# A change to a kernel

A Trainium2 kernel in Tile for eight cores. Each change is traced through the code before it is run; then its result is given, and at the end why.

## The inputs

From the reference program:

~~~python
kernel_name = 'mk_adj_resnorm_d2_adj_r2_9f2fad'
~~~

The reference program's inputs, by name, type and shape, before any split over the cores:

~~~text
x: bfloat16 [64, 128, 128]
adj: bfloat16 [64, 128, 128]
L0_gnn_W1: bfloat16 [128, 64]
L0_gnn_b1: bfloat16 [128]
L0_gnn_W2: bfloat16 [128, 128]
L0_gnn_b2: bfloat16 [128]
L0_gnn_Wa: bfloat16 [128, 128]
L0_gnn_Wd1: bfloat16 [128, 128]
L0_gnn_bd1: bfloat16 [128]
L0_gnn_Wd2: bfloat16 [128, 128]
L0_gnn_bd2: bfloat16 [128]
L1_gnn_weight: bfloat16 [128, 128]
L1_gnn_bias: bfloat16 [128]
~~~

## The kernel

This version passes the check below. Lines that stand in the diff are not repeated here, as marked.

~~~python
import math
from contextlib import ExitStack
from concourse import mybir, bass
F32 = mybir.dt.float32
BF = mybir.dt.bfloat16
AF = mybir.ActivationFunctionType
OP = mybir.AluOpType
ET = mybir.EngineType
LN2 = math.log(2.0)
# ... lines 10 to 16 stand in the diff
def kernel(tc, ins, outs):
    nc = tc.nc
    out = outs[0]
    with ExitStack() as st:
        cst = st.enter_context(tc.sbuf_pool(name="cst", bufs=1))
        wk = st.enter_context(tc.sbuf_pool(name="wk", bufs=3))
        pbig = st.enter_context(tc.psum_pool(name="pbig", bufs=3))
        py = st.enter_context(tc.psum_pool(name="py", bufs=1))
        st.enter_context(tc.manual_schedule(engines={ET.PE, ET.Activation, ET.DVE, ET.Pool}))
# ... lines 26 to 31 stand in the diff
            V.tensor_copy(out=o, in_=i)
        def acopy(o, i):
# ... lines 34 to 40 stand in the diff
        wd2n = con([128, 128], BF, "wd2n")
        WL = con([128, 128], BF, "WL")
        b1 = con([128, 1], BF, "b1")
        bd1 = con([128, 1], BF, "bd1")
        b2r = con([128, 128], BF, "b2r")
        bd2r = con([128, 128], BF, "bd2r")
        blr = con([128, 128], BF, "blr")
# ... lines 48 to 68 stand in the diff
        vcopy(idd[:], ident[:].unsqueeze(2).to_broadcast([128, 128, 2]))
        tri = con([128, 128], BF, "tri")
        P.affine_select(out=tri[:], in_=ones[:], compare_op=OP.is_gt, fill=0.0, base=0, pattern=[[1, 128]], channel_multiplier=-1)
        gi = con([128, 1], mybir.dt.int32, "gi")
        for h in range(2):
            P.iota(gi[64 * h:64 * h + 64, :], pattern=[[0, 1]], base=0, channel_multiplier=1)
        gb = con([128, 1], F32, "gb")
        V.tensor_scalar(out=gb[:], in0=gi[:], scalar1=-math.sqrt(0.5), scalar2=None, op0=OP.mult)
        gscale = math.sqrt(0.5) * 63.0 / 5.0
        iop = con([128, 2, 32], F32, "iop")
        P.memset(iop[:], -5.0)
        for h in range(2):
            P.iota(iop[:, h, 16 * h:16 * h + 16], pattern=[[1, 16]], base=1, channel_multiplier=0, allow_small_or_imprecise_dtypes=True)
        pid32 = con([128, 1], F32, "pid32")
        for h in range(4):
            P.iota(pid32[32 * h:32 * h + 32, :], pattern=[[0, 1]], base=0, channel_multiplier=1, allow_small_or_imprecise_dtypes=True)
        mhalf = con([128, NB], F32, "mhalf")
        P.memset(mhalf[:], -0.5)
        par = con([128, 2], F32, "par")
        V.tensor_scalar(out=par[:, 0:1], in0=pid32[:], scalar1=15.5, scalar2=None, op0=OP.is_lt)
        V.tensor_scalar(out=par[:, 1:2], in0=pid32[:], scalar1=15.5, scalar2=None, op0=OP.is_gt)
        NZ = con([128, NB, 128], BF, "NZ")
        AT2 = con([128, NB, 128, 2], BF, "AT2")
# ... lines 92 to 97 stand in the diff
            for k in range(4):
# ... lines 99 to 150 stand in the diff
        dis = con([128, NB], F32, "dis")
# ... lines 152 to 215 stand in the diff
            for hf in range(2):
                T.matmul(hp[:, 512 * hf:512 * hf + 512], lhsT=W1T[64 * hf:64 * hf + 64, :], rhs=g[64 * hf:64 * hf + 64, :], start=True, stop=True)
# ... lines 218 to 245 stand in the diff
            if b < NB:
                ymm(b, rb2[:, b, :], A2d[:, b, :, 0])
                for s in range(8):
                    ymm(b, m[:, s, :], Ss[0][:, s // 2, :, s % 2])
            else:
                for c in (0, 2, 1, 3):
                    if c % 2:
                        vcopy(fen[:, c // 2:c // 2 + 1], yT[c // 2][0:1, 0:1])
                    sl = slice(32 * c, 32 * c + 32)
                    for e in range(2):
                        for s in range(8):
                            ymm(2 * c + e, m[sl, s, :], Ss[e][sl, s // 2, :, s % 2])
                for c in range(2):
                    vcopy(fen[:, 2 + c:3 + c], yT[c][0:1, 0:1])
        yS = con([128, NB, 128], BF, "yS")
# ... lines 261 to 303 stand in the diff
            for k in range(n):
# ... lines 305 to 314 stand in the diff
                nm = wk.tile([128, 4], F32, name="nm")
                V.scalar_tensor_tensor(out=nm[:, 0:n], in0=mv[:, 0:n, 0], scalar=-1.0, in1=rs[:, 0:n], op0=OP.mult, op1=OP.mult)
            for k in range(n):
                if k in dve:
# ... lines 319 to 335 stand in the diff
            mv, rs = ln_stats(src, n)
# ... lines 337 to 346 stand in the diff
            for k in range(2):
                for g in range(2):
# ... lines 349 to 357 stand in the diff
            mv, rs = ln_stats(src2, n)
            yield
            ln_apply(src2, lambda k: mine[:, k // 2, k % 2, :], mv, rs, n, dve2)
            yield
# ... lines 362 to 418 stand in the diff
~~~

## The check

Each version is built for the chip and then run in the instruction-level simulator with its race detector on. The run must end, and the outputs must be finite and agree with the reference within bounds. A version can fail by a data race, a semaphore race, a deadlock, NaN or inf, wrong values, a read of memory that it has not written, or a refusal by the build. The simulator fills memory that was never written with NaN and refuses most reads of bytes that still belong to an earlier tile. Tile gives a tile its slot at its first write; tiles of one tag take their slots in the order in which the code first writes them, while other ready work may be reordered; a deadlock over slots is found when the kernel is built.

## Change 1, to the kernel above

~~~diff
--- before.py
+++ after.py
@@ -10,7 +10,8 @@
 NB = 8
 EPS = 1e-5
 ORDER = [0, 1, 2, 3, 8, 4, 5, 6, 7]
-POOL_S = {0, 2, 4, 5, 6}
+POOL_S = {0, 1, 2, 3, 4, 5, 6}
+ACT_EV = {1, 3, 5}
 def input_shard_spec():
     ax = ("core_a", "core_b", "hbm")
     return {"x": (ax, None, None), "adj": (ax, None, None)}
@@ -26,6 +27,8 @@
         V, A, P, T = nc.vector, nc.scalar, nc.gpsimd, nc.tensor
         def big(dt=F32, n=1024):
             return pbig.tile([128, n], dt, name="big", tag="big")
+        def bank(h, name, dt=F32):
+            return py.tile([128, 512 if dt == F32 else 1024], dt, name=name, tag=f"y{h}")
         def con(shape, dt, name):
             return cst.tile(shape, dt, name=name)
         def vcopy(o, i):
@@ -34,7 +37,7 @@
             A.activation(out=o, in_=i, func=AF.Copy)
         An = con([128, NB, 128], BF, "An")
         Xn = con([128, NB, 128], BF, "Xn")
-        w1n = con([128, 64], BF, "w1n")
+        w1d = con([128, 128], BF, "w1d")
         w2n = con([128, 128], BF, "w2n")
         wan = con([128, 128], BF, "wan")
         wd1n = con([128, 128], BF, "wd1n")
@@ -48,21 +51,25 @@
         S_, C_ = nc.sync.dma_start, nc.scalar.dma_start
         S_(out=An[:, 0:4, :], in_=ins["adj"][0:4].rearrange("b n m -> n b m"))
         C_(out=An[:, 4:8, :], in_=ins["adj"][4:8].rearrange("b n m -> n b m"))
+        S_(out=w1d[:, 0:64], in_=ins["L0_gnn_W1"][:, :])
+        C_(out=w2n[:], in_=ins["L0_gnn_W2"][:, :])
+        S_(out=wan[:], in_=ins["L0_gnn_Wa"][:, :])
+        C_(out=w1d[:, 64:128], in_=ins["L0_gnn_W1"][:, :])
         S_(out=Xn[:], in_=ins["x"][:, :, :].rearrange("b n m -> n b m"))
-        S_(out=wan[:], in_=ins["L0_gnn_Wa"][:, :])
-        S_(out=w1n[:], in_=ins["L0_gnn_W1"][:, :])
-        S_(out=w2n[:], in_=ins["L0_gnn_W2"][:, :])
-        S_(out=b2r[:], in_=ins["L0_gnn_b2"][:].partition_broadcast(128))
+        C_(out=b2r[:], in_=ins["L0_gnn_b2"][:].partition_broadcast(128))
         S_(out=b1[:], in_=ins["L0_gnn_b1"][:].unsqueeze(1))
         S_(out=wd1n[:], in_=ins["L0_gnn_Wd1"][:, :])
         S_(out=wd2n[:], in_=ins["L0_gnn_Wd2"][:, :])
+        S_(out=bd2r[:], in_=ins["L0_gnn_bd2"][:].partition_broadcast(128))
         S_(out=bd1[:], in_=ins["L0_gnn_bd1"][:].unsqueeze(1))
-        S_(out=bd2r[:], in_=ins["L0_gnn_bd2"][:].partition_broadcast(128))
         S_(out=WL[:], in_=ins["L1_gnn_weight"][:, :])
         S_(out=blr[:], in_=ins["L1_gnn_bias"][:].partition_broadcast(128))
         A.preload_act_table(AF.Derivative_Erf)
         ones = con([128, 128], BF, "ones")
         P.memset(ones[:], 1.0)
+        warm = bank(0, "warm")
+        for _ in range(22):
+            T.matmul(warm[:, 0:128], lhsT=ones[:], rhs=ones[:], start=True, stop=True)
         ident = con([128, 128], BF, "ident")
         P.affine_select(out=ident[:], in_=ones[:], compare_op=OP.is_equal, fill=0.0, base=0, pattern=[[-1, 128]], channel_multiplier=1)
         idd = con([128, 128, 2], BF, "idd")
@@ -92,6 +99,60 @@
         A2d = con([128, NB, 128, 2], BF, "A2d")
         vals = con([128, NB + 1, 8], BF, "vals")
         vcmp = con([128, NB + 1, 8], BF, "vcmp")
+        ov = con([128, NB], BF, "ov")
+        k1 = con([128, NB], F32, "k1")
+        Pm = con([128, NB, 32], BF, "Pm")
+        WT = con([128, 5, 128], BF, "WT")
+        W1T, W2T, WaT, Wd1T, Wd2T = (WT[:, k, :] for k in range(5))
+        XT = con([128, NB, 128], BF, "XT")
+        Wab = con([128, 128], BF, "Wab")
+        b2c = con([128, 128], BF, "b2c")
+        bd2c = con([128, 128], BF, "bd2c")
+        rf = con([128, NB + 1, 128], BF, "rf")
+        rb2 = con([128, NB, 128], BF, "rb2")
+        G = {}
+        def AT(b):
+            return AT2[:, b, :, 0]
+        def gauss_mm(grp):
+            ep = big()
+            for u, b in enumerate(grp):
+                for q in range(4):
+                    for hf in range(2):
+                        lhs = vals[:, b, 4 * hf + q:4 * hf + q + 1].to_broadcast([128, 64])
+                        T.matmul(ep[64 * hf:64 * hf + 64, 512 * u + 128 * q:512 * u + 128 * q + 128], lhsT=lhs, rhs=ident[:], start=True, stop=True)
+            return ep
+        def gauss_act(grp, ep):
+            n = len(grp)
+            g = con([128, 2, 512], BF, f"g{grp[0]}")
+            A.activation(out=g[:, 0:n, :], in_=ep[:, 0:512 * n].rearrange("p (u n) -> p u n", u=n), func=AF.Derivative_Erf, bias=gb[:], scale=gscale)
+            for u, b in enumerate(grp):
+                G[b] = g[:, u, :]
+        def gauss(grp):
+            gauss_act(grp, gauss_mm(grp))
+        def mkcmp(lo, hi):
+            n = hi - lo
+            eq = wk.tile([128, NB, 7], BF, name="eq")
+            vcopy(vcmp[:, lo:hi, 0:1], vals[:, lo:hi, 0:1])
+            V.tensor_tensor(out=eq[:, 0:n, :], in0=vals[:, lo:hi, 1:8], in1=vals[:, lo:hi, 0:7], op=OP.is_equal)
+            V.scalar_tensor_tensor(out=vcmp[:, lo:hi, 1:8], in0=eq[:, 0:n, :], scalar=-1e30, in1=vals[:, lo:hi, 1:8], op0=OP.mult, op1=OP.add)
+        Em, St, Ht, Mt = {}, {}, {}, {}
+        def st_e(b):
+            E = wk.tile([128, 4, 128, 2], BF, name="Em", bufs=5)
+            src = AT2[:, b] if b < NB else Rc2[:]
+            V.tensor_tensor(out=E[:], in0=src.unsqueeze(1).to_broadcast([128, 4, 128, 2]),
+                            in1=vcmp[:, b, :].rearrange("p (a e) -> p a e", e=2).unsqueeze(2).to_broadcast([128, 4, 128, 2]), op=OP.is_equal)
+            Em[b] = E
+        def st_s(b):
+            St[b] = []
+            for e in range(1 if b < NB else 2):
+                S = con([128, 4, 128, 2], BF, f"S{b}{e}")
+                a2 = A2d[:, b] if b < NB else A2c[:, e]
+                if b in POOL_S:
+                    for sp in range(4):
+                        P.tensor_tensor(out=S[:, sp], in0=Em[b][:, sp], in1=a2, op=OP.mult)
+                else:
+                    V.tensor_tensor(out=S[:], in0=Em[b][:], in1=a2.unsqueeze(1).to_broadcast([128, 4, 128, 2]), op=OP.mult)
+                St[b].append(S)
         tvs = []
         for h in range(2):
             tp = big()
@@ -99,52 +160,41 @@
                 T.matmul(tp[:, 256 * k:256 * k + 256], lhsT=An[:, 4 * h + k, :], rhs=idd[:].rearrange("p a b -> p (a b)"), start=True, stop=True)
             tvs.append(tp[:].rearrange("p (b i e) -> p b i e", b=4, e=2))
         V.tensor_scalar(out=NZ[:], in0=An[:], scalar1=0.0, scalar2=None, op0=OP.not_equal)
-        misc = big()
-        ct = misc[:, 0:512]
-        cp = misc[:, 512:1024]
+        misc = bank(1, "misc")
+        ct, cp, cp2, bp = misc[:, 0:128], misc[:, 128:256], misc[:, 256:384], misc[:, 384:512]
         for b in range(NB):
             T.matmul(ct[:, b:b + 1], lhsT=NZ[:, b, :], rhs=ones[:, 0:1], start=True, stop=True)
-        ov = con([128, NB], BF, "ov")
-        k1 = con([128, NB], F32, "k1")
-        Pm = con([128, NB, 32], BF, "Pm")
+        wps = bank(0, "wps", BF)
+        for k, src in enumerate((w1d, w2n, wan)):
+            T.transpose(wps[:, 128 * k:128 * k + 128], src[:], ident[:])
         for k in range(4):
             V.max(out=vals[:, k, :], in_=tvs[0][:, k, :, 0])
         acopy(AT2[:, 0:4], tvs[0])
+        e01 = gauss_mm([0, 1])
         V.tensor_scalar(out=ov[:], in0=ct[:, 0:NB], scalar1=8.5, scalar2=None, op0=OP.is_gt)
         T.matmul(ct[:, 8:16], lhsT=tri[:], rhs=ov[:], start=True, stop=True)
         for k in range(4):
             V.max(out=vals[:, 4 + k, :], in_=tvs[1][:, k, :, 0])
         acopy(AT2[:, 4:8], tvs[1])
         V.scalar_tensor_tensor(out=k1[:], in0=ct[:, 8:16], scalar=1.0, in1=ov[:], op0=OP.add, op1=OP.mult)
+        gauss_act([0, 1], e01)
+        gauss([2, 3])
         V.tensor_tensor(out=Pm[:].rearrange("p (a b) c -> p a b c", b=2), in0=iop[:].unsqueeze(1).to_broadcast([128, 4, 2, 32]),
                         in1=k1[:].rearrange("p (a b) -> p a b", b=2).unsqueeze(3).to_broadcast([128, 4, 2, 32]), op=OP.is_equal)
-        def AT(b):
-            return AT2[:, b, :, 0]
-        G = {}
-        def gauss(grp):
-            ep = big()
-            for u, b in enumerate(grp):
-                for q in range(4):
-                    for hf in range(2):
-                        lhs = vals[:, b, 4 * hf + q:4 * hf + q + 1].to_broadcast([128, 64])
-                        T.matmul(ep[64 * hf:64 * hf + 64, 512 * u + 128 * q:512 * u + 128 * q + 128], lhsT=lhs, rhs=ident[:], start=True, stop=True)
-            n = len(grp)
-            g = con([128, 2, 512], BF, f"g{grp[0]}")
-            A.activation(out=g[:, 0:n, :], in_=ep[:, 0:512 * n].rearrange("p (u n) -> p u n", u=n), func=AF.Derivative_Erf, bias=gb[:], scale=gscale)
-            for u, b in enumerate(grp):
-                G[b] = g[:, u, :]
-        def mkcmp(lo, hi):
-            n = hi - lo
-            eq = wk.tile([128, NB, 7], BF, name="eq")
-            vcopy(vcmp[:, lo:hi, 0:1], vals[:, lo:hi, 0:1])
-            V.tensor_tensor(out=eq[:, 0:n, :], in0=vals[:, lo:hi, 1:8], in1=vals[:, lo:hi, 0:7], op=OP.is_equal)
-            V.scalar_tensor_tensor(out=vcmp[:, lo:hi, 1:8], in0=eq[:, 0:n, :], scalar=-1e30, in1=vals[:, lo:hi, 1:8], op0=OP.mult, op1=OP.add)
-        gauss([0, 1])
         for c in range(4):
             for e in range(2):
-                T.matmul(cp[32 * c:32 * c + 32, 0:128], lhsT=Pm[:, 2 * c + e, :], rhs=AT(2 * c + e), start=(e == 0), stop=(e == 1), skip_group_check=True)
+                T.matmul(cp[32 * c:32 * c + 32, :], lhsT=Pm[:, 2 * c + e, :], rhs=AT(2 * c + e), start=(e == 0), stop=(e == 1), skip_group_check=True)
         for b in range(NB):
             T.matmul(ct[:, 16 + b:17 + b], lhsT=AT(b), rhs=ones[:, 0:1], start=True, stop=True)
+        mkcmp(0, NB)
+        st_e(0)
+        V.tensor_tensor(out=A2d[:, 0:2], in0=AT2[:, 0:2], in1=AT2[:, 0:2], op=OP.mult)
+        st_s(0)
+        vcopy(WT[:, 0:3, :], wps[:, 0:384].rearrange("p (b i) -> p b i", b=3))
+        gauss([4, 5])
+        xps = bank(0, "xps", BF)
+        for b in range(NB):
+            T.transpose(xps[:, 128 * b:128 * b + 128], Xn[:, b, :], ident[:])
         deg = con([128, NB], F32, "deg")
         nz = con([128, NB], F32, "nz")
         degs = con([128, NB], F32, "degs")
@@ -152,64 +202,23 @@
         Ac = con([128, 128], BF, "Ac")
         v8 = con([128, 8], F32, "v8")
         Rc2 = con([128, 128, 2], BF, "Rc2")
-        vcopy(Ac[:], cp[:, 0:128])
-        V.max(out=v8[:], in_=cp[:, 0:128])
+        vcopy(Ac[:], cp)
+        V.max(out=v8[:], in_=cp)
         V.tensor_scalar(out=deg[:], in0=ct[:, 16:16 + NB], scalar1=1.0, scalar2=None, op0=OP.add)
         acb = Ac[:].unsqueeze(2).to_broadcast([128, 128, 2])
         V.scalar_tensor_tensor(out=Rc2[:], in0=acb, scalar=v8[:, 7:8], in1=acb, op0=OP.is_lt, op1=OP.mult)
         V.tensor_scalar(out=nz[:], in0=deg[:], scalar1=0.0, scalar2=None, op0=OP.is_equal)
         V.max(out=vals[:, NB, :], in_=Rc2[:, :, 0])
         V.tensor_tensor(out=degs[:], in0=deg[:], in1=nz[:], op=OP.add)
-        P.tensor_tensor(out=dis[:], in0=degs[:], in1=mhalf[:], op=OP.pow)
-        gauss([2, 3])
-        mkcmp(0, NB)
-        w1d = con([128, 128], BF, "w1d")
-        for h in range(2):
-            vcopy(w1d[:, 64 * h:64 * h + 64], w1n[:])
-        WT = con([128, 5, 128], BF, "WT")
-        W1T, W2T, WaT, Wd1T, Wd2T = (WT[:, k, :] for k in range(5))
-        Wab = con([128, 128], BF, "Wab")
-        b2c = con([128, 128], BF, "b2c")
-        bd2c = con([128, 128], BF, "bd2c")
-        wps = big(BF, 1024)
-        for k, src in enumerate((w1d, w2n, wan)):
-            T.transpose(wps[:, 128 * k:128 * k + 128], src[:], ident[:])
-        vcopy(WT[:, 0:3, :], wps[:, 0:384].rearrange("p (b i) -> p b i", b=3))
-        gauss([4, 5])
-        XT = con([128, NB, 128], BF, "XT")
-        xps = big(BF, 1024)
-        for b in range(NB):
-            T.transpose(xps[:, 128 * b:128 * b + 128], Xn[:, b, :], ident[:])
+        gauss([6, 7])
+        st_e(1)
+        mkcmp(NB, NB + 1)
+        gauss([8])
         vcopy(XT[:], xps[:].rearrange("p (b i) -> p b i", b=NB))
-        bp = big()
-        T.matmul(bp[:, 0:128], lhsT=ones[:], rhs=W2T, start=True, stop=True)
-        V.scalar_tensor_tensor(out=b2c[:], in0=bp[:, 0:128], scalar=-LN2, in1=b2r[:], op0=OP.mult, op1=OP.add)
-        V.tensor_tensor(out=Wab[:], in0=WaT, in1=b2c[:], op=OP.mult)
-        gauss([6, 7])
-        rf = con([128, NB + 1, 128], BF, "rf")
-        rb2 = con([128, NB, 128], BF, "rb2")
-        rp = big()
-        for b in range(NB):
-            T.matmul(rp[:, 128 * b:128 * b + 128], lhsT=XT[:, b, :], rhs=WaT, start=True, stop=True)
-        vcopy(rf[:, 0:NB, :], rp[:].rearrange("p (b i) -> p b i", b=NB))
-        gauss([8])
-        mkcmp(NB, NB + 1)
+        st_s(1)
         A.preload_act_table(AF.Softplus)
         b1f = con([128, 1], F32, "b1f")
         vcopy(b1f[:], b1[:])
-        cp2 = big()
-        for c in range(4):
-            for e in range(2):
-                T.matmul(cp2[32 * c:32 * c + 32, 0:128], lhsT=Pm[:, 2 * c + e, :], rhs=rf[:, 2 * c + e, :], start=(e == 0), stop=(e == 1), skip_group_check=True)
-        vcopy(rf[:, NB, :], cp2[:, 0:128])
-        yT = [py.tile([128, 512], F32, name=f"y{h}") for h in range(2)]
-        first = set()
-        fen = con([1, 4], F32, "fen")
-        Ht, Wt, St, Mt = {}, {}, {}, {}
-        def ymm(b, lhsT, rhs):
-            T.matmul(yT[b // 4][:, 128 * (b % 4):128 * (b % 4) + 128], lhsT=lhsT, rhs=rhs,
-                     start=(b // 4) not in first, stop=True, skip_group_check=True)
-            first.add(b // 4)
         def st_h(b):
             g = G[b]
             hp = big()
@@ -218,28 +227,52 @@
             h = wk.tile([128, 8, 128], BF, name="h")
             A.activation(out=h[:], in_=hp[:].rearrange("p (s n) -> p s n", s=8), func=AF.Softplus, bias=b1f[:], scale=math.sqrt(math.pi) / 2)
             Ht[b] = h
-        def st_s(b):
-            Em = wk.tile([128, 4, 128, 2], BF, name="Em")
-            src = AT2[:, b] if b < NB else Rc2[:]
-            V.tensor_tensor(out=Em[:], in0=src.unsqueeze(1).to_broadcast([128, 4, 128, 2]),
-                            in1=vcmp[:, b, :].rearrange("p (a e) -> p a e", e=2).unsqueeze(2).to_broadcast([128, 4, 128, 2]), op=OP.is_equal)
-            Ss = []
-            for e in range(1 if b < NB else 2):
-                S = con([128, 4, 128, 2], BF, f"S{b}{e}")
-                a2 = A2d[:, b] if b < NB else A2c[:, e]
-                if b in POOL_S:
-                    for sp in range(4):
-                        P.tensor_tensor(out=S[:, sp], in0=Em[:, sp], in1=a2, op=OP.mult)
-                else:
-                    V.tensor_tensor(out=S[:], in0=Em[:], in1=a2.unsqueeze(1).to_broadcast([128, 4, 128, 2]), op=OP.mult)
-                Ss.append(S)
-            St[b] = Ss
+        rp = big()
+        for b in range(NB):
+            T.matmul(rp[:, 128 * b:128 * b + 128], lhsT=XT[:, b, :], rhs=WaT, start=True, stop=True)
+        T.matmul(bp, lhsT=ones[:], rhs=W2T, start=True, stop=True)
+        st_h(0)
+        vcopy(rf[:, 0:NB, :], rp[:].rearrange("p (b i) -> p b i", b=NB))
+        V.scalar_tensor_tensor(out=b2c[:], in0=bp, scalar=-LN2, in1=b2r[:], op0=OP.mult, op1=OP.add)
+        V.tensor_tensor(out=A2d[:, 2:8], in0=AT2[:, 2:8], in1=AT2[:, 2:8], op=OP.mult)
+        V.tensor_tensor(out=Wab[:], in0=WaT, in1=b2c[:], op=OP.mult)
+        for c in range(4):
+            for e in range(2):
+                T.matmul(cp2[32 * c:32 * c + 32, :], lhsT=Pm[:, 2 * c + e, :], rhs=rf[:, 2 * c + e, :], start=(e == 0), stop=(e == 1), skip_group_check=True)
+        st_e(2)
+        st_s(2)
+        rq = big()
+        for b in range(NB):
+            T.matmul(rq[:, 128 * b:128 * b + 128], lhsT=XT[:, b, :], rhs=Wab[:], start=True, stop=True)
+        st_h(1)
+        vcopy(rf[:, NB, :], cp2)
+        vcopy(rb2[:], rq[:].rearrange("p (b i) -> p b i", b=NB))
+        wq = bank(0, "wq", BF)
+        for k, src in enumerate((wd1n, wd2n)):
+            T.transpose(wq[:, 128 * k:128 * k + 128], src[:], ident[:])
+        vcopy(WT[:, 3:5, :], wq[:, 0:256].rearrange("p (b i) -> p b i", b=2))
+        bq = bank(1, "bq")
+        T.matmul(bq[:, 0:128], lhsT=ones[:], rhs=Wd2T, start=True, stop=True)
+        yT = []
+        first = set()
+        fen = con([1, 4], F32, "fen")
+        A2c = con([128, 2, 128, 2], BF, "A2c")
+        a2t = con([128, 128, 2], BF, "a2t")
+        def ymm(b, lhsT, rhs):
+            T.matmul(yT[b // 4][:, 128 * (b % 4):128 * (b % 4) + 128], lhsT=lhsT, rhs=rhs,
+                     start=(b // 4) not in first, stop=True, skip_group_check=True)
+            first.add(b // 4)
         def st_w(b):
             wp = big()
             for s in range(8):
                 T.matmul(wp[:, 128 * s:128 * s + 128], lhsT=Ht[b][:, s, :], rhs=W2T, start=True, stop=True)
             m = wk.tile([128, 8, 128], BF, name="m")
-            V.tensor_tensor(out=m[:], in0=wp[:].rearrange("p (s n) -> p s n", s=8), in1=rf[:, b, :].unsqueeze(1).to_broadcast([128, 8, 128]), op=OP.mult)
+            wv = wp[:].rearrange("p (s n) -> p s n", s=8)
+            if b in ACT_EV:
+                ws = wk.tile([128, 8, 128], BF, name="ws", bufs=2)
+                acopy(ws[:], wv)
+                wv = ws[:]
+            V.tensor_tensor(out=m[:], in0=wv, in1=rf[:, b, :].unsqueeze(1).to_broadcast([128, 8, 128]), op=OP.mult)
             Mt[b] = m
         def st_y(b):
             m, Ss = Mt[b], St[b]
@@ -261,43 +294,22 @@
         uS = con([128, NB, 128], BF, "uS")
         x1 = con([128, NB, 128], BF, "x1")
         ATn = con([128, NB, 128], BF, "ATn")
-        dbf = con([128, NB], BF, "dbf")
-        dB = con([128, NB, 128], BF, "dB")
+        Id = con([128, NB, 128], BF, "Id")
         tS = con([128, NB // 2, 2, 2, 64], BF, "tS")
         bd1f = con([128, 1], F32, "bd1f")
-        def prep_a():
-            V.tensor_scalar(out=nz[:], in0=nz[:], scalar1=-1.0, scalar2=1.0, op0=OP.mult, op1=OP.add)
-            V.tensor_tensor(out=dis[:], in0=dis[:], in1=nz[:], op=OP.mult)
-            vcopy(dbf[:], dis[:])
-            dp = big()
-            for b in range(NB):
-                T.matmul(dp[:, 128 * b:128 * b + 128], lhsT=dbf[:, b:b + 1].to_broadcast([128, 128]), rhs=ident[:], start=True, stop=True)
-            acopy(dB[:], dp[:].rearrange("p (b i) -> p b i", b=NB))
-        def prep_b():
-            for h in range(2):
-                ap_ = big()
-                for k in range(4):
-                    o = ap_[:, 128 * k:128 * k + 128]
-                    T.matmul(o, lhsT=An[:, 4 * h + k, :], rhs=ident[:], start=(k == 0), stop=False, skip_group_check=True)
-                    T.matmul(o, lhsT=ident[:], rhs=ident[:], start=False, stop=True, skip_group_check=True)
-                for k in range(4):
-                    b = 4 * h + k
-                    V.scalar_tensor_tensor(out=ATn[:, b, :], in0=ap_[:, 128 * k:128 * k + 128], scalar=dis[:, b:b + 1], in1=dB[:, b, :], op0=OP.mult, op1=OP.mult)
-                yield
-        def prep_c():
-            wq = big(BF, 1024)
-            for k, src in enumerate((wd1n, wd2n)):
-                T.transpose(wq[:, 128 * k:128 * k + 128], src[:], ident[:])
-            vcopy(WT[:, 3:5, :], wq[:, 0:256].rearrange("p (b i) -> p b i", b=2))
-            vcopy(bd1f[:], bd1[:])
-            bq = big()
-            T.matmul(bq[:, 0:128], lhsT=ones[:], rhs=Wd2T, start=True, stop=True)
-            V.scalar_tensor_tensor(out=bd2c[:], in0=bq[:, 0:128], scalar=-LN2, in1=bd2r[:], op0=OP.mult, op1=OP.add)
-        def prep_rb2():
-            rq = big()
-            for b in range(NB):
-                T.matmul(rq[:, 128 * b:128 * b + 128], lhsT=XT[:, b, :], rhs=Wab[:], start=True, stop=True)
-            vcopy(rb2[:], rq[:].rearrange("p (b i) -> p b i", b=NB))
+        def prep_d():
+            P.tensor_tensor(out=dis[:], in0=degs[:], in1=mhalf[:], op=OP.pow)
+            P.tensor_scalar(out=nz[:], in0=nz[:], scalar1=-1.0, scalar2=1.0, op0=OP.mult, op1=OP.add)
+            P.tensor_tensor(out=dis[:], in0=dis[:], in1=nz[:], op=OP.mult)
+        def prep_b(h):
+            s4 = slice(4 * h, 4 * h + 4)
+            ap_ = big()
+            for k in range(4):
+                o = ap_[:, 128 * k:128 * k + 128]
+                T.matmul(o, lhsT=An[:, 4 * h + k, :], rhs=Id[:, 4 * h + k, :], start=(k == 0), stop=False, skip_group_check=True)
+                T.matmul(o, lhsT=ident[:], rhs=Id[:, 4 * h + k, :], start=False, stop=True, skip_group_check=True)
+            V.tensor_tensor(out=ATn[:, s4, :], in0=ap_[:, 0:512].rearrange("p (b i) -> p b i", b=4),
+                            in1=dis[:, s4].unsqueeze(2).to_broadcast([128, 4, 128]), op=OP.mult)
         def ln_stats(src, n):
             st6 = wk.tile([128, 4, 6], F32, name="st6")
             mv = wk.tile([128, 4, 2], F32, name="mv")
@@ -305,10 +317,8 @@
                 V.bn_stats(out=st6[:, k, :], in_=src(k))
             for k in range(n):
                 V.bn_aggr(out=mv[:, k, :], in_=st6[:, k, :])
-            ve = wk.tile([128, 4], F32, name="ve")
-            V.tensor_scalar(out=ve[:, 0:n], in0=mv[:, 0:n, 1], scalar1=EPS, scalar2=None, op0=OP.add)
             rs = wk.tile([128, 4], F32, name="rs")
-            P.tensor_tensor(out=rs[:, 0:n], in0=ve[:, 0:n], in1=mhalf[:, 0:n], op=OP.pow)
+            P.tensor_scalar(out=rs[:, 0:n], in0=mv[:, 0:n, 1], scalar1=EPS, scalar2=-0.5, op0=OP.add, op1=OP.pow)
             return mv, rs
         def ln_apply(src, dst, mv, rs, n, dve):
             if len(dve) < n:
@@ -319,17 +329,17 @@
                     V.tensor_scalar(out=dst(k), in0=src(k), scalar1=mv[:, k, 0:1], scalar2=rs[:, k:k + 1], op0=OP.subtract, op1=OP.mult)
                 else:
                     A.activation(out=dst(k), in_=src(k), func=AF.Identity, scale=rs[:, k:k + 1], bias=nm[:, k:k + 1])
-        def node_group(lo, hi, mine, dve1, dve2):
+        def node_group(lo, hi, mine, ps, dve1, dve2):
             n = hi - lo
             acopy(yS[:, lo:hi, :], yT[lo // 4][:, 128 * (lo % 4):128 * (lo % 4) + 128 * n].rearrange("p (b n) -> p b n", b=n))
             yield
-            pz = big()
-            zp, wp = pz[:, 0:128 * n], pz[:, 512:512 + 128 * n]
+            zp = ps()[:, 0:128 * n]
             T.matmul(zp, lhsT=Wd1T, rhs=yS[:, lo:hi, :], start=True, stop=True)
+            A.activation(out=uS[:, lo:hi, :], in_=zp.rearrange("p (b n) -> p b n", b=n), func=AF.Softplus, bias=bd1f[:])
+            yield
+            wp = ps()[:, 0:128 * n]
             T.matmul(wp, lhsT=ident[:], rhs=Xn[:, lo:hi, :], start=True, stop=False, skip_group_check=True)
             T.matmul(wp, lhsT=ones[0:1, :], rhs=bd2c[0:1, :].unsqueeze(1).to_broadcast([1, n, 128]), start=False, stop=False, skip_group_check=True)
-            A.activation(out=uS[:, lo:hi, :], in_=zp.rearrange("p (b n) -> p b n", b=n), func=AF.Softplus, bias=bd1f[:])
-            yield
             for k in range(n):
                 T.matmul(wp[:, 128 * k:128 * k + 128], lhsT=uS[:, lo + k, :], rhs=Wd2T, start=False, stop=True, skip_group_check=True)
             src = lambda k: wp[:, 128 * k:128 * k + 128]
@@ -337,10 +347,13 @@
             yield
             ln_apply(src, lambda k: x1[:, lo + k, :], mv, rs, n, dve1)
             yield
-            pt = big()
-            tp, op_ = pt[:, 0:128 * n], pt[:, 512:512 + 128 * n]
+            tp = ps()[:, 0:128 * n]
             for k in range(n):
                 T.matmul(tp[:, 128 * k:128 * k + 128], lhsT=x1[:, lo + k, :], rhs=ATn[:, lo + k, :], start=True, stop=True)
+            for p in range(n // 2):
+                acopy(tS[:, lo // 2 + p].rearrange("d k g i -> d g i k"), tp[:, 256 * p:256 * p + 256].rearrange("d (g i k) -> d g i k", g=2, k=2))
+            yield
+            op_ = ps()[:, 0:128 * n]
             opv = op_.rearrange("p (a k d) -> p a k d", k=2, d=128)
             T.matmul(op_, lhsT=ones[0:1, :], rhs=blr[0:1, :].unsqueeze(1).to_broadcast([1, n, 128]), start=True, stop=False, skip_group_check=True)
             x1v = x1[:, lo:hi, :].rearrange("p (a g) d -> p a g d", g=2)
@@ -349,9 +362,6 @@
                     T.matmul(opv[64 * g:64 * g + 64, :, k, :], lhsT=ident[:].rearrange("p (i k) -> p k i", k=2)[:, k, :], rhs=x1v[:, :, g, :],
                              start=False, stop=False, skip_group_check=True)
             for p in range(n // 2):
-                acopy(tS[:, lo // 2 + p].rearrange("d k g i -> d g i k"), tp[:, 256 * p:256 * p + 256].rearrange("d (g i k) -> d g i k", g=2, k=2))
-            yield
-            for p in range(n // 2):
                 for k in range(2):
                     T.matmul(opv[:, p, k, :], lhsT=tS[:, lo // 2 + p, k].rearrange("d g i -> d (g i)"), rhs=WL[:], start=False, stop=True, skip_group_check=True)
             src2 = lambda k: op_[:, 128 * k:128 * k + 128]
@@ -362,57 +372,76 @@
         groups = [(0, 4), (4, 6), (6, 8)]
         mines = [con([128, (hi - lo) // 2, 2, 128], BF, f"mine{lo}") for lo, hi in groups]
         evs = [con([128, 8, (hi - lo) // 2, 256], BF, f"every{lo}") for lo, hi in groups]
-        A2c = con([128, 2, 128, 2], BF, "A2c")
-        a2t = con([128, 128, 2], BF, "a2t")
         orow = out[:, :, :].rearrange("(r a g) (i k) d -> a (g i) r (k d)", r=8, g=2, k=2)
         with tc.collective(replica_groups=[list(range(8))], shared_outs=[e[:] for e in evs], sems=3) as cc:
             def send(i):
                 lo, hi = groups[i]
                 inc = cc.remote_dma_broadcast_einops(evs[i][:].rearrange("p r a n -> p r (a n)"), mines[i][:].rearrange("p a k n -> p (a k n)"),
                                                      remote_sem=cc.sems[i], repeat="R p f -> S p R f")
+                return inc
+            def recv(i, inc):
+                lo, hi = groups[i]
                 cc.wait_inc(cc.sems[i], inc, acquire=[evs[i][:]])
                 for a in range((hi - lo) // 2):
-                    (nc.sync if a == 0 else nc.scalar).dma_start(out=orow[lo // 2 + a], in_=evs[i][:, :, a, :])
-            for h in range(2):
-                V.tensor_tensor(out=A2d[:, 4 * h:4 * h + 4], in0=AT2[:, 4 * h:4 * h + 4], in1=AT2[:, 4 * h:4 * h + 4], op=OP.mult)
-            st_s(0)
-            st_h(0)
-            st_s(1)
-            st_h(1)
+                    nc.sync.dma_start(out=orow[lo // 2 + a], in_=evs[i][:, :, a, :])
             V.tensor_tensor(out=a2t[:], in0=Rc2[:], in1=Rc2[:], op=OP.mult)
+            st_e(3)
+            st_s(3)
+            V.scalar_tensor_tensor(out=bd2c[:], in0=bq[:, 0:128], scalar=-LN2, in1=bd2r[:], op0=OP.mult, op1=OP.add)
             for e in range(2):
                 V.tensor_scalar(out=A2c[:, e], in0=a2t[:], scalar1=par[:, e:e + 1], scalar2=None, op0=OP.mult)
-            st_s(2)
-            prep_rb2()
-            prep_a()
-            prep_c()
-            fills = [prep_b()]
-            gens = []
-            def pump(k):
+            vcopy(bd1f[:], bd1[:])
+            yT.extend([bank(0, "yT0"), bank(1, "yT1")])
+            gens = {}
+            def step(g, k=1):
                 for _ in range(k):
-                    if fills:
-                        if next(fills[0], "end") == "end":
-                            fills.pop(0)
+                    next(gens[g], None)
+            prev = None
             for i, b in enumerate(ORDER):
+                st_w(b)
+                if prev is not None:
+                    st_y(prev)
                 if i + 2 < len(ORDER):
                     st_h(ORDER[i + 2])
-                st_w(b)
-                if i + 3 < len(ORDER):
-                    st_s(ORDER[i + 3])
-                pump(1)
-                st_y(b)
-                pump(1)
-                if b == 8:
-                    fills.append(node_group(0, 4, mines[0], (), ()))
-                if b == 5:
-                    while fills:
-                        pump(1)
-                    send(0)
-                    fills.append(node_group(4, 6, mines[1], (), ()))
-            while fills:
-                pump(1)
-            send(1)
-            fills.append(node_group(6, 8, mines[2], (0,), (0,)))
-            while fills:
-                pump(1)
-            send(2)
+                if i == 0:
+                    st_e(8)
+                    st_s(8)
+                elif i == 1:
+                    prep_d()
+                    st_e(4)
+                    st_s(4)
+                    P.tensor_tensor(out=Id[:], in0=ident[:].unsqueeze(1).to_broadcast([128, NB, 128]),
+                                    in1=dis[:].unsqueeze(2).to_broadcast([128, NB, 128]), op=OP.mult)
+                elif i == 2:
+                    st_e(5)
+                    st_s(5)
+                elif i == 3:
+                    st_e(6)
+                    st_s(6)
+                elif i == 4:
+                    st_e(7)
+                    st_s(7)
+                    prep_b(0)
+                if prev == 8:
+                    gens[0] = node_group(0, 4, mines[0], lambda: bank(0, "n0"), (), ())
+                if 0 in gens:
+                    step(0, 2)
+                if i == 6:
+                    prep_b(1)
+                if prev == 5:
+                    step(0, 9)
+                    inc0 = send(0)
+                    gens[1] = node_group(4, 6, mines[1], lambda: bank(0, "n1"), (1,), (1,))
+                    step(1, 2)
+                prev = b
+            st_y(prev)
+            step(1, 1)
+            gens[2] = node_group(6, 8, mines[2], lambda: bank(1, "n2"), (1,), (1,))
+            for _ in range(9):
+                step(2)
+                step(1)
+            inc1 = send(1)
+            inc2 = send(2)
+            recv(0, inc0)
+            recv(1, inc1)
+            recv(2, inc2)
~~~

### Trace

1. The diff in order.
 - Constants: `POOL_S` gains 1 and 3; `ACT_EV` is new.
 - `bank(h, ...)`: one-bank tiles under tags y0 and y1 in `py`, bufs=1.
 - Weights: `w1n` becomes `w1d`, filled by two DMAs; other loads are reordered.
 - `warm`: 22 matmuls into y0.
 - Gauss helpers, `mkcmp`, `st_e` and `st_s` move up; `Em` gets bufs=5.
 - `misc` shrinks to one bank holding ct, cp, cp2 and bp. wps, xps and wq go to y0, bq to y1.
 - `st_w` gains an ACT evacuation through `ws`.
 - `prep_a` and `prep_c` go. `prep_d`, `Id` and `prep_b(h)` come in.
 - LayerNorm: `ve` goes and one Pool `tensor_scalar` makes `rs`.
 - `node_group` takes a `ps` source, one bank per stage.
 - Collective: sends are split from `recv`, and the main loop is resequenced.

2. PSUM space. `pbig` has 3 tiles of 4 KiB, 6 banks; `py` has two tags of 2 KiB, 2 banks. A BF `bank` is 1024×2 = 2048 bytes. Eight banks exactly, so it fits.

3. Tag y0 with one slot: is any tile first written before its predecessor's last read is issued? The order is warm, wps, xps, wq, yT0, n0 (four tiles), n1 (four tiles). wps is read by `vcopy(WT[:, 0:3, :], ...)` before the xps transposes. xps is read by `vcopy(XT[:], ...)` before wq. wq is read by `vcopy(WT[:, 3:5, :], ...)` before yT0. Every release precedes the next first write in code order, so no cycle arises there.

4. Tag y1: misc, bq, yT1, n2. The last misc readers are the `b2c` operation on bp and `vcopy(rf[:, NB, :], cp2)`; both precede bq's matmul. bq is read by `bd2c` before `yT.extend` and the first yT1 write. Closed.

5. misc packs several groups in one bank. Does a start flag destroy an open sum? The Trainium skill's PSUM page says a start clears the written bits of the whole bank in the quadrants written, not the data. For cp, quadrant c runs e=0 with start and e=1 immediately after; cp2 does the same. Nothing starts in that quadrant between the pair. ct and bp are single matmuls. The data already in ct columns 0..15 survive later starts. All of cp's 128 partitions are written by c = 0..3. No partial sum is lost.

6. pbig rotation: tvs0 s0, tvs1 s1, e01 s2, g23 s0, g45 s1, g67 s2, g8 s0, rp s1, hp0 s2, rq s0, hp1 s1. hp1 needs rp's copy, which stands after `st_h(0)` and before `st_h(1)`. The first wp takes s2 after hp0's activation. e01's `gauss_act` precedes `gauss([2, 3])`, so no engine waits on something behind itself.

7. Moved reads: who writes first? `mkcmp(0, NB)` follows all eight `V.max` calls. `st_s(0)` follows `A2d[:, 0:2]`; `st_s(1)` uses the same write; `st_s(2)` follows `A2d[:, 2:8]`. `gauss([8])` follows the `V.max` into `vals[:, NB, :]`. `st_e(8)` at i=0 follows `mkcmp(NB, NB + 1)`, and A2c is written before the loop. `rp` follows XT, and `rq` follows Wab, which follows b2c. `b1f` precedes `st_h(0)`, and `bd1f` precedes the loop. Each reader has its writer under the same name.

8. Loop, ORDER 0,1,2,3,8,4,5,6,7. i=0: `st_w(0)`, no `st_y`, `st_h(2)`, S8. i=1: `st_w(1)`, `st_y(0)`, `st_h(3)`, prep_d, S4, Id. i=4: `st_w(8)`, `st_y(3)`, `st_h(5)`, S7, prep_b(0). i=5: `st_w(4)`, `st_y(8)`, then group 0 begins. S5, S6, S7 come at i=2, 3, 4, each before use. With three slots, h and m are read one or two trips after their writes. Does group 0 read yT0 too early? Batches 0..3 are summed and `st_y(8)` has added its part, so yT0 is complete.

9. `st_y(8)` row tiles: c=0 and c=1 both write yT0 from different row tiles, which the skill's PSUM page forbids together. `vcopy(fen[...], yT[c // 2][0:1, 0:1])` lies between them, reading after c=0 and forcing c=1 to wait. c=2 and c=3 on yT1 have the same fence, and the final copies hold back `st_y(4)`. yT1's start comes once, at `ymm(4)`, through `first`.

10. node_group stages: seven yields, so eight calls finish it. Group 0 gets 2 at i=5, 2 at i=6, and 2+9 at i=7. Within it zp is read by Softplus before wp's first write; wp is read by both LayerNorm parts before tp; tp is evacuated into tS before op_. ATn 0:4 is written at i=4, ATn 4:8 at i=6. Group 1 starts at i=7 after `st_y(5)`, takes bank 0 after group 0 ends, and has copied its yT1 columns before `st_y(6)` adds to other columns. Group 2 starts after `st_y(7)`, and its first stage copies yT1 before n2 claims bank 1. Nine alternations finish both groups on different banks.

11. ATn: An times Id gives A[j,m]·dis[j]; the identity term adds the diagonal; `dis` per partition completes D(A+I)D transposed. `prep_d` zeroes dis where deg is 0, as the removed `prep_a` did, on one engine, with degs still intact. The old dB was also built from bf16 dis. The first start in the bank and the no-start columns overwrite correctly. Values agree.

12. Operand legality. The new Pool operations touch only SBUF (mv, rs, degs, nz, Id), which matters since Pool cannot reach PSUM. `P.tensor_scalar` with `add` then `pow` uses an operation Pool already ran as `tensor_tensor`; the skill does not say whether the fused form is allowed. `acopy(ws[:], wv)` is an ordinary ScalarE PSUM read, adding one bf16 rounding for three batches. `prep_b` has one PSUM input.

13. Collective: three sends on separate `cc.sems[i]`, one wait each with its own `inc`. Could a deferred wait be met by another increment? Each index has exactly one broadcast and one wait. `mines` are separate constants, never rewritten, and the output DMA from `evs[i]` follows its wait. The internals of `wait_inc` are not printed, but distinct semaphores keep them apart.

14. SBUF grows by about 4 KiB for Em and 4 KiB for ws, small against 208 KiB of usable space.

15. Weighing: no fault is established. The riskiest access is the one-slot reuse of y0 and y1 across yT and the node stages; `acopy(yS[:, lo:hi, :], ...)` preceding the first `ps()` write closes it. The fused Pool pow and the deferred waits leave residual doubt. The forecast is a pass.

Verdict before the run: it passes the check (chance of passing: 77 in 100).

### Result

The version was refused by the build.

~~~text
AssertionError: tensor_scalar on nc.gpsimd: op0=add and op1=pow must each be one of bypass, add, subtract, mult, max, min, is_equal, is_gt, is_ge, is_le, is_lt, the Pool engine's TENSOR_SCALAR op set (neuron-cc: NCC_IXCG966 "Instruction engine check failed (Pool)"; a bit-vector op pair is a Vector-engine-only form there, NCC_IBIR766). not_equal and the bit-vector ops run on nc.vector.tensor_scalar; divide, pow, mod and abs_max on neither engine's tensor_scalar
~~~

## Trying a fix

The build refuses a `tensor_scalar` on `nc.gpsimd` with op0=add and op1=pow. The only printed line with that pair is the new one in `ln_stats`, `P.tensor_scalar(out=rs[:, 0:n], ... op0=OP.add, op1=OP.pow)`. The message admits add on Pool but puts pow on neither engine's `tensor_scalar`, so moving the fused line to VectorE cannot help. Step 12 named this form but left it as a doubt. The change removed `ve` and the Pool `tensor_tensor` pow that the passing kernel used. A repair can form variance plus EPS separately and raise it with `mhalf`; both operations can stay on Pool. The other printed Pool `tensor_scalar`, in `prep_d`, uses mult and add, both listed, and `dis` already gets its pow by `tensor_tensor`.

~~~diff
--- before.py
+++ after.py
@@ -319,5 +319,7 @@
                 V.bn_aggr(out=mv[:, k, :], in_=st6[:, k, :])
             rs = wk.tile([128, 4], F32, name="rs")
-            P.tensor_scalar(out=rs[:, 0:n], in0=mv[:, 0:n, 1], scalar1=EPS, scalar2=-0.5, op0=OP.add, op1=OP.pow)
+            ve = wk.tile([128, 4], F32, name="ve")
+            P.tensor_scalar(out=ve[:, 0:n], in0=mv[:, 0:n, 1], scalar1=EPS, scalar2=None, op0=OP.add)
+            P.tensor_tensor(out=rs[:, 0:n], in0=ve[:, 0:n], in1=mhalf[:, 0:n], op=OP.pow)
             return mv, rs
         def ln_apply(src, dst, mv, rs, n, dve):
~~~

Pool now runs a lone add, which its listed set admits, and a `tensor_tensor` pow of the form the passing kernel used. The new `ve` has three small slots in `wk`, is read at once by the next Pool line, and can hold up no other tile. The arithmetic is that of the passing kernel. The refusal hid the rest of the resequenced version: single-slot banks and interleaved node groups remain untested, though the trace finds their releases in order. Chance of passing: 82 in 100.

The patched version passed the check.

The run confirms that with the add and the power apart the build accepts the version and the check passes; the patched version was not run on a chip. The patch cures the fault for the check. It gives up the one-instruction form and brings back `ve`, but keeps the change's removal of the Vector add. No printed line shows another place to mend.

## Why change 1 failed

Each operation of a `tensor_scalar` has to be in the set of the engine that runs it, as the build's message states; what a `tensor_tensor` may do there is a separate matter. Before the change these lines were protected by their split: the Vector engine added EPS, and Pool took the power with its exponent in a second tensor.

On a chip. The build refuses this version, so no program exists and nothing reaches a chip.

The trace in hindsight. Step 12 went wrong. It reached the deciding line and asked the right question, but leaned on "an operation Pool already ran as `tensor_tensor`" and left the fused form open; step 15 carried it on as "residual doubt". Legality was carried from one instruction to another. Step 15 also ranked the one-slot reuse of y0 and y1 as the riskiest access, ahead of the fused power, and so forecast a pass.

The printed code gave a strong hint. The kernel keeps a tile `mhalf` filled with -0.5 only to feed `pow` as a second tensor, though a scalar would be simpler, and every other printed `tensor_scalar` uses add, mult, subtract or a comparison. The message gives the exact operation set.

The patched version's pass bears out the forecast for the rest of the change. Steps 10 and 14 also hold on a recount.

To carry over. When a change fuses two instructions into one `tensor_scalar`, check each operation against that instruction's own set on that engine; `pow` passing in a Pool `tensor_tensor` does not admit it as `op1` of `tensor_scalar`.
